# A change to a kernel

A Trainium2 kernel in raw Bass. Each change is traced through the code before it is run; then its result is given, and at the end why.

## The inputs

From the reference program:

~~~python
kernel_name = 'mk_seq_preln_d1_jaxref_r4_45c061'
~~~

The reference program's inputs, by name, type and shape:

~~~text
L0_attn_x: float32 [4, 512, 512]
L0_attn_Wq: float32 [512, 512]
L0_attn_Wk: float32 [512, 512]
L0_attn_Wv: float32 [512, 512]
L0_attn_Wo: float32 [512, 512]
L0_attn_Wg1: float32 [512, 32]
L0_attn_Wg2: float32 [32, 512]
L0_attn_norm_weight: float32 [512]
L0_ffn_gate_W_packed: int32 [4096, 256]
L0_ffn_gate_scales: float32 [4096, 16]
L0_ffn_up_W_packed: int32 [4096, 256]
L0_ffn_up_scales: float32 [4096, 16]
L0_ffn_down_W_packed: int32 [512, 2048]
L0_ffn_down_scales: float32 [512, 128]
~~~

## The kernel

This version passes the check below. Parts that the changes do not touch are left out, as marked.

~~~python
from contextlib import ExitStack
import numpy as np
import concourse.bass as bass
from concourse import mybir
from concourse.alu_op_type import AluOpType as ALU
ACT = mybir.ActivationFunctionType
F32 = mybir.dt.float32
F32R = mybir.dt.float32r
F16 = mybir.dt.float16
I32 = mybir.dt.int32
P = 128
BATCH, SEQ, EMBED = 4, 512, 512
HEADS, HD = 16, 32
MLP = 4096
KT = EMBED // P
CHUNKS = SEQ // P
TILES = BATCH * CHUNKS
QB = 4
# ... lines 19 to 21 left out
TB = 512
TBS = TILES * P // TB
LN_EPS, RMS_EPS = 1e-5, 1e-6
# ... lines 25 to 27 left out
def shape_constants():
    f = np.float32
    half = HD // 2
    theta = np.power(f(10000.0), f(-2.0) * np.arange(half, dtype=f) / f(HD)).astype(f)
# ... lines 32 to 34 left out
    rot = rot.reshape(2, CHUNKS, P, HD).transpose(2, 0, 1, 3).astype(f)
    lam = -(2.0 ** (-8.0 * (np.arange(HEADS) + 1.0) / HEADS)).astype(f).astype(np.float64)
# ... lines 37 to 39 left out
    mask = mask.reshape(KT, QB, P, P).transpose(2, 1, 0, 3).astype(f)
    decay_q = np.exp(lam[:, None] * (i[None, :] + 1.0)).reshape(KT, QB, P)
    decay_q = np.repeat(decay_q.transpose(1, 0, 2), HD, axis=0).astype(f)
    decay_k = np.exp(lam[None, :] * (P - 1.0 - i[:, None])).astype(f)
    lam_c = np.repeat(np.exp(lam * P).reshape(KT, QB).T, HD, axis=0).astype(f)
    c = np.ascontiguousarray
    return {"rot": c(rot), "mask": c(mask), "decay_q": c(decay_q), "decay_k": c(decay_k),
            "lam_c": c(lam_c), "ident": np.eye(P, dtype=f)}
def build(nc, x, wq, wk, wv, wo, wg1, wg2, norm_w, packed, scales,
          rot, mask, decay_q, decay_k, lam_c, ident, out):
    ctx = ExitStack()
    with ctx:
        def sb(name, shape, dt=F32, scope=ctx):
            return scope.enter_context(nc.sbuf_tensor(name, shape, dt))
        def sem(name):
            return ctx.enter_context(nc.semaphore(name))
        acc = sb("acc", [P, TILES, EMBED])
        idt = sb("idt", [P, P])
        pk = sb("pk", [P, UNITS, 512], I32)
        sc = sb("sc", [P, UNITS, 512])
        nib = sb("nib", [P, 512], I32)
        wf = sb("wf", [P, 2, 512])
# ... lines 62 to 67 stand in the diff
        bst = sb("bst", [P, 6])
        bst1 = sb("bst1", [P, TILES, 6])
        with ExitStack() as early:
            w_in = sb("w_in", [P, 3, KT * 512], F32, early)
        wh0 = sb("wh0", [P, UNITS, 1024], F32R)
        wl0 = sb("wl0", [P, UNITS, 1024], F32R)
        with ExitStack() as att_w:
            w_hi = [sb(f"w_hi{n}", [P, KT, 512], F32R, att_w) for n in range(4)]
            w_lo = [sb(f"w_lo{n}", [P, KT, 512], F32R, att_w) for n in range(4)]
        x1h = sb("x1h", [P, KT, TILES * P], F32R)
        x1l = sb("x1l", [P, KT, TILES * P], F32R)
        with ExitStack() as att:
            g1h = sb("g1h", [P, KT, P], F32R, att)
            g1l = sb("g1l", [P, KT, P], F32R, att)
            g2s = sb("g2s", [P, 512], F32R, att)
            nw = sb("nw", [P, KT], F32, att)
            rotT = sb("rotT", [P, 2, CHUNKS, HD], F32, att)
            maskT = sb("maskT", [P, QB, 512], F32, att)
            dqT = sb("dqT", [P, KT, P], F32, att)
            dkT = sb("dkT", [P, HEADS], F32, att)
            lamT = sb("lamT", [P, KT], F32, att)
            xn = sb("xn", [P, 512], F32, att)
            xth = sb("xth", [P, KT, P], F32R, att)
            xtl = sb("xtl", [P, KT, P], F32R, att)
            qa = sb("qa", [P, 2, 512], F32, att)
            rb = sb("rb", [P, 2, 512], F32, att)
            qr = sb("qr", [P, 2, 512], F32, att)
            g1_in = rb[:, 1, 0:KT * HD].rearrange("p (k d) -> p k d", k=KT)
            g2_in = rb[:, 0, :]
            kd = sb("kd", [P, 512], F32, att)
# ... lines 98 to 100 left out
            g4 = sb("g4", [P, P], F32R, att)
            g4h = sb("g4h", [P, P], F32R, att)
            vs = sb("vs", [P, 2, 512], F32, att)
            tg = sb("tg", [P, 512], F32, att)
            pr = sb("pr", [P, QB, 512], F32, att)
            st = sb("st", [P, KT, P], F32, att)
            xg = sb("xg", [P, 512], F32, att)
            sq = sb("sq", [P, 512], F32, att)
            oth = sb("oth", [P, KT, P], F32R, att)
            otl = sb("otl", [P, KT, P], F32R, att)
            ms = sb("ms", [P, HEADS], F32, att)
            rr = sb("rr", [P, HEADS], F32, att)
        wh1 = sb("wh1", [P, UNITS, 1024], F32R)
        wl1 = sb("wl1", [P, UNITS, 1024], F32R)
        hx = [sb(f"hx{n}", [P, 512]) for n in range(2)]
        hh = [sb(f"hh{n}", [P, 512], F32R) for n in range(2)]
        hl = [sb(f"hl{n}", [P, 512], F32R) for n in range(2)]
        wh, wl = [wh0, wh1], [wl0, wl1]
        bank = [ctx.enter_context(nc.psum_tensor(f"bank{n}", [P, 512], F32)) for n in range(8)]
# ... lines 120 to 126 stand in the diff
        s_unit = [sem(f"s_unit{u}") for u in range(UNITS)]
        s_out = sem("s_out")
        s_whi = sem("s_whi")
        s_wlo = sem("s_wlo")
        s_wob = sem("s_wob")
        s_ghi = sem("s_ghi")
        s_glo = sem("s_glo")
# ... lines 134 to 139 stand in the diff
        qk_ps, g1_ps, v_ps, gate_ps = sem("qk_ps"), sem("g1_ps"), sem("v_ps"), sem("gate_ps")
        g_hi, g_lo = sem("g_hi"), sem("g_lo")
        qk_tanh, qk_silu = sem("qk_tanh"), sem("qk_silu")
        v_sb, gate_tanh = sem("v_sb"), sem("gate_tanh")
        rope_a, rope_b, rope_c = sem("rope_a"), sem("rope_b"), sem("rope_c")
        kd_done = sem("kd_done")
        qkt_ps, qt_sb, kt_sb, qd_sb = sem("qkt_ps"), sem("qt_sb"), sem("kt_sb"), sem("qd_sb")
        score_ps, prob_sb = sem("score_ps"), sem("prob_sb")
        inter_ps, o_ps, kv_ps = sem("inter_ps"), sem("o_ps"), sem("kv_ps")
        st_scaled, st_done = sem("st_scaled"), sem("st_done")
        xg_done, sq_done, ms_done, on_done = (sem("xg_done"), sem("sq_done"), sem("ms_done"),
                                              sem("on_done"))
        ot_ps, ot_hi, ot_lo, wo_ps = sem("ot_ps"), sem("ot_hi"), sem("ot_lo"), sem("wo_ps")
        x1_done, x1_row, bn_done = sem("x1_done"), sem("x1_row"), sem("bn_done")
# ... lines 154 to 168 left out
        NT = 11
        def batches(eng, body):
            for c in range(CHUNKS):
                body(0, c)
            with eng.Fori(1, BATCH - 1) as b:
                for c in range(CHUNKS):
                    body(b, c)
            for c in range(CHUNKS):
                body(BATCH - 1, c)
        def near_end(b, c, ahead):
            return isinstance(b, int) and b * CHUNKS + c + ahead >= TILES
        def at_start(b, c):
            return isinstance(b, int) and b == 0 and c == 0
        def kvs(b, c):
            return b * (CHUNKS - 1) + c
        block = ctx.enter_context(nc.Block())
        @block.sync
        def _(sp):
# ... lines 187 to 213 stand in the diff
            def load_unit(q, u):
                sp.dma_start(pk[:, u, :], packed[bass.ds(q * UNITS + u, 1), :, :]
                             .rearrange("a p w -> p (a w)")).then_inc(s_unit[u], 16)
                src = scales[bass.ds(q * UNITS + u, 1), :, :].rearrange("a r w -> (a r) w")
                sp.dma_start(sc[:, u, :], src.unsqueeze(1).broadcast_to([8, 16, 512])
                             ).then_inc(s_unit[u], 16)
            for u in range(UNITS):
                load_unit(0, u)
            with sp.Fori(1, BLOCKS) as q:
                for u in range(UNITS):
                    sp.wait_ge(dq_f, q * UNITS - UNITS + u + 1)
                    load_unit(q, u)
            ov = out.rearrange("b (c p) d -> p (b c) d", p=P)
            for tb in range(TBS):
                sp.wait_ge(y_add, 4 * (TBS * (BLOCKS - 1) + tb + 1))
                sp.dma_start(ov[:, 4 * tb:4 * tb + 4, :], acc[:, 4 * tb:4 * tb + 4, :]
                             ).then_inc(s_out, 16)
            sp.wait_ge(s_out, 16 * TBS)
# ... lines 232 to 258 stand in the diff
                if not (isinstance(t, int) and t == 0):
                    act.wait_ge(rope_c, t)
                A(qa[:, 0, :], BQ[:], ACT.Tanh, scale=0.5)
                A(qa[:, 1, :], BK[:], ACT.Tanh, scale=0.5).then_inc(qk_tanh, 1)
            def v_copy(t, par):
                act.wait_ge(v_ps, t + 1)
                if not (isinstance(t, int) and t < 2):
                    act.wait_ge(o_ps, t - 1)
                A(vs[:, par, :], BV[:], ACT.Copy).then_inc(v_sb, 1)
            def tanh_gate(t):
                act.wait_ge(gate_ps, t + 1)
                act.wait_ge(xg_done, t)
                A(tg[:], BS[3][:], ACT.Tanh, scale=0.5).then_inc(gate_tanh, 1)
            def square(t):
                act.wait_ge(xg_done, t + 1)
                act.wait_ge(ot_ps, t)
                A(sq[:], xg[:], ACT.Square).then_inc(sq_done, 1)
            def ot_hi_(t):
                act.wait_ge(ot_ps, t + 1)
                act.wait_ge(wo_ps, t)
                A(oth[:], BS[2][:].rearrange("p (k t) -> p k t", k=KT), ACT.Copy).then_inc(ot_hi, 1)
            def unit_hi(k, u, par):
# ... lines 281 to 291 stand in the diff
              ACT.Copy).then_inc(s_whi, 1)
            def tile(b, c):
                t = CHUNKS * b + c
                act.wait_ge(qkt_ps, t + 1)
                act.wait_ge(score_ps, QB * t)
                A(qT[:], BS[0][:].rearrange("p (k t) -> p k t", k=KT), ACT.Copy).then_inc(qt_sb, 1)
                A(kT[:], BS[1][:].rearrange("p (k t) -> p k t", k=KT), ACT.Copy).then_inc(kt_sb, 1)
# ... lines 299 to 312 stand in the diff
                    unit_hi(b, b, 0)
            batches(act, tile)
            square(TILES - 1)
            ot_hi_(TILES - 1)
            with act.Fori(0, TILES // 2) as h:
                for par in range(2):
                    act.wait_ge(x1t_ps, 2 * h + par + 1)
                    A(x1h[:, :, bass.ds((2 * h + par) * P, P)],
                      BX[par][:].rearrange("p (k t) -> p k t", k=KT), ACT.Copy
                      ).then_inc(x1t_hi, 1)
            def step(q, par_q, tb):
                s = TBS * q + tb
                for par in range(2):
                    act.wait_ge(g_ps[par], s + 1)
                    act.wait_ge(h_lo[par], s)
                    A(hx[par][:], BG[par][:], ACT.Square).then_inc(h_sq[par], 1)
                    act.wait_ge(h_arg[par], s + 1)
                    A(hx[par][:], hx[par][:], ACT.Tanh, scale=GELU_C * GELU_A
                      ).then_inc(h_tanh[par], 1)
                    if par == 1 and tb >= 1 and not (isinstance(q, int) and q == BLOCKS - 1):
                        unit_hi(UNITS * (q + 1) + tb - 1, tb - 1, 1 - par_q)
                    act.wait_ge(h_prod[par], s + 1)
                    act.wait_ge(y_ps[par], s)
                    A(hh[par][:], hx[par][:], ACT.Copy).then_inc(h_hi[par], 1)
            pairs(act, step)
# ... lines 338 to 350 stand in the diff
                for _ in range(3):
                    done(V.scalar_tensor_tensor(out=tt, in0=r, scalar=-0.5, in1=r,
                                                op0=ALU.mult, op1=ALU.mult))
                    done(V.tensor_tensor(tt, tt, vv, ALU.mult))
# ... lines 355 to 395 stand in the diff
                V.scalar_tensor_tensor(out=qa[:, 0, :], in0=qa[:, 0, :], scalar=1.0, in1=BQ[:],
                                       op0=ALU.add, op1=ALU.mult)
                V.scalar_tensor_tensor(out=qa[:, 1, :], in0=qa[:, 1, :], scalar=1.0, in1=BK[:],
                                       op0=ALU.add, op1=ALU.mult).then_inc(qk_silu, 1)
            def gated(t):
                dve.wait_ge(o_ps, t + 1)
                dve.wait_ge(gate_tanh, t + 1)
                dve.wait_ge(on_done, t)
                V.scalar_tensor_tensor(out=xg[:], in0=tg[:], scalar=1.0, in1=BO[:],
                                       op0=ALU.add, op1=ALU.mult).then_inc(xg_done, 1)
            def normed(t):
                dve.wait_ge(sq_done, t + 1)
# ... lines 408 to 414 stand in the diff
                                ALU.mult).then_inc(on_done, 1)
            def ot_lo_(t):
                dve.wait_ge(ot_hi, t + 1)
                V.tensor_tensor(otl[:], BS[2][:].rearrange("p (k t) -> p k t", k=KT),
                                oth[:].bitcast(F32), ALU.subtract).then_inc(ot_lo, 1)
# ... lines 420 to 426 stand in the diff
                dve.wait_ge(bn_done, t + 1)
                V.tensor_scalar(bst1[:, bass.ds(t, 1), :].rearrange("p a d -> p (a d)"), bst[:],
                                1.0, None, ALU.mult).then_inc(bst_done, 1)
            def unit_bits(k, u, loads):
                w = pk[:, bass.ds(u, 1), :].rearrange("p a w -> p (a w)")
                for n, wait in enumerate(loads):
                    dve.wait_ge(s_unit[n], wait)
                k5 = 5 * k
                V.tensor_scalar(nib[:], w, 12, 0x000F0000, ALU.logical_shift_left,
# ... lines 436 to 442 left out
                V.tensor_scalar(w, w, 12, -0x7FFF8000, ALU.logical_shift_left,
                                ALU.bitwise_and).then_inc(dq_bits, 1)
                dve.wait_ge(dq_bits, k5 + 4)
                V.tensor_tensor(nib[:], nib[:], w, ALU.bitwise_or).then_inc(dq_bits, 1)
            def unit_scale(k, u):
                dve.wait_ge(dq_bits, 5 * k + 5)
                dve.wait_ge(dq_lo, k)
                s = sc[:, bass.ds(u, 1), :].rearrange("p a w -> p w a")
                V.scalar_tensor_tensor(out=wf[:].rearrange("p a w -> p w a"),
# ... lines 452 to 464 stand in the diff
                dve.wait_ge(qkt_ps, t)
                if b is not None:
                    dve.wait_ge(kd_done, kvs(b, min(c + 1, CHUNKS - 1)))
# ... lines 468 to 489 stand in the diff
                    gated(t - 1)
                dve.wait_ge(qt_sb, t + 1)
                dve.wait_ge(o_ps, t)
                V.tensor_tensor(qdT[:], BS[0][:].rearrange("p (k t) -> p k t", k=KT), dqT[:],
                                ALU.mult).then_inc(qd_sb, 1)
# ... lines 495 to 510 stand in the diff
                    dve.wait_ge(kv_ps, kvs(b, c) + 1)
                    if c:
                        dve.wait_ge(st_scaled, b * (CHUNKS - 2) + c)
                    else:
# ... lines 515 to 521 stand in the diff
                            ins = V.tensor_copy(st[rows, :, cols], kv)
# ... lines 523 to 530 stand in the diff
            batches(dve, tile)
            gated(TILES - 1)
            normed(TILES - 1)
            ot_lo_(TILES - 1)
            add_x1(TILES - 1)
            dve.wait_ge(bst_done, TILES)
            dve.wait_ge(x1_row, TILES)
# ... lines 538 to 544 stand in the diff
                if not (isinstance(t, int) and t < 2):
                    dve.wait_ge(x1t_ps, t - 1)
                V.tensor_scalar(wf[:, par, :].rearrange("p (j n m) -> p j n m", j=2, n=2), src,
                                ln2[:, bass.ds(t, 1), 0], r2[:, bass.ds(t, 1)],
                                ALU.subtract, ALU.mult).then_inc(n2_done, 1)
            def x1_lo(h, par):
                t = 2 * h + par
                dve.wait_ge(x1t_hi, t + 1)
                V.tensor_tensor(x1l[:, :, bass.ds(t * P, P)],
                                BX[par][:].rearrange("p (k t) -> p k t", k=KT),
                                x1h[:, :, bass.ds(t * P, P)].bitcast(F32),
                                ALU.subtract).then_inc(x1t_lo, 1)
# ... lines 557 to 559 left out
            with dve.Fori(0, TILES // 2 - 1) as h:
# ... lines 561 to 563 left out
            x1_lo(TILES // 2 - 1, 0)
            x1_lo(TILES // 2 - 1, 1)
            def add_y(s, tb):
                dve.wait_ge(y_ps[1], s + 1)
                for j in range(4):
                    row = acc[:, 4 * tb + j, :]
                    V.tensor_tensor(row, row, BY[j][:], ALU.add).then_inc(y_add, 1)
            def step(q, par_q, tb):
                s = TBS * q + tb
                dequant = tb >= 1 and not (isinstance(q, int) and q == BLOCKS - 1)
                k = UNITS * (q + 1) + tb - 1
                for par in range(2):
                    dve.wait_ge(h_sq[par], s + 1)
                    V.scalar_tensor_tensor(out=hx[par][:], in0=hx[par][:], scalar=1.0 / GELU_A,
                                           in1=BG[par][:], op0=ALU.add, op1=ALU.mult
# ... lines 579 to 587 left out
                    V.scalar_tensor_tensor(out=hx[par][:], in0=hx[par][:], scalar=1.0,
                                           in1=BG[par][:], op0=ALU.add, op1=ALU.mult
# ... lines 590 to 592 left out
                    V.scalar_tensor_tensor(out=hx[par][:], in0=hx[par][:], scalar=0.5,
                                           in1=BU[par][:], op0=ALU.mult, op1=ALU.mult
                                           ).then_inc(h_prod[par], 1)
                    if par == 0 and not (isinstance(s, int) and s == 0):
                        add_y(s - 1, (tb - 1) % TBS)
                    dve.wait_ge(h_hi[par], s + 1)
                    V.tensor_tensor(hl[par][:], hx[par][:], hh[par][:].bitcast(F32),
                                    ALU.subtract).then_inc(h_lo[par], 1)
# ... lines 601 to 603 left out
        def _(pool):
            def rope_b_(t, c):
                pool.wait_ge(qk_silu, t + 1)
                pool.wait_ge(rope_c, t)
                half = "p a (h s d) -> p (a h) s d"
                for s in range(2):
                    ins = nc.gpsimd.tensor_tensor(
                        rb[:].rearrange(half, s=2, d=HD // 2)[:, :, s, :],
                        qa[:].rearrange(half, s=2, d=HD // 2)[:, :, 1 - s, :],
# ... lines 613 to 618 stand in the diff
                nc.gpsimd.tensor_tensor(kd[:].rearrange("p (h d) -> p h d", d=HD),
                                        qr[:, 1, :].rearrange("p (h d) -> p h d", d=HD),
                                        dkT[:].unsqueeze(2).broadcast_to([P, HEADS, HD]),
                                        ALU.mult).then_inc(kd_done, 1)
            def unit_lo(k, u, par):
                pool.wait_ge(dq_hi, k + 1)
                nc.gpsimd.tensor_tensor(
                    wl[par][:, bass.ds(u, 1), :].rearrange("p a w -> p (a w)"),
# ... lines 627 to 632 stand in the diff
            decay_k_(0, 0, 0)
            def tile(b, c):
                t = CHUNKS * b + c
                if not near_end(b, c, 1):
                    rope_b_(t + 1, (c + 1) % CHUNKS)
                    if c == CHUNKS - 1:
                        decay_k_(b + 1, 0, t + 1)
                    elif c + 1 < CHUNKS - 1:
                        decay_k_(b, c + 1, t + 1)
                if 1 <= c < CHUNKS - 1:
                    pool.wait_ge(inter_ps, kvs(b, c))
                    pool.wait_ge(st_done, kvs(b, c))
                    nc.gpsimd.tensor_tensor(st[:], st[:], lamT[:].unsqueeze(2)
                                            .broadcast_to([P, KT, P]), ALU.mult
                                            ).then_inc(st_scaled, 1)
                if c == 2 and not near_end(b, c, 4):
                    unit_lo(b, b, 0)
            batches(pool, tile)
            def step(q, par_q, tb):
                if tb >= 1 and not (isinstance(q, int) and q == BLOCKS - 1):
# ... lines 653 to 655 left out
        def _(pe):
            def split3(dst, ws, xs, start, stop):
                (w_h, w_l), (x_h, x_l) = ws, xs
                pe.matmul(dst, w_h, x_h, start=start, stop=False)
                pe.matmul(dst, w_h, x_l, start=False, stop=False)
                return pe.matmul(dst, w_l, x_h, start=False, stop=stop)
            def project(dst, n):
                for k in range(KT):
                    ins = split3(dst[:], (xth[:, k, :], xtl[:, k, :]),
                                 (w_hi[n][:, k, :], w_lo[n][:, k, :]), k == 0, k == KT - 1)
                return ins
            def transposes(dst, src):
                for k in range(KT):
                    ins = pe.transpose(dst[:, P * k:P * k + P], src[:, P * k:P * k + P], idt[:])
# ... lines 670 to 691 stand in the diff
                pe.wait_ge(prob_sb, QB * t)
                pe.matmul(BS[3][:], g4[:], g2s[:], start=True, stop=True).then_inc(gate_ps, 1)
            def o_transpose(t):
                pe.wait_ge(on_done, t + 1)
# ... lines 696 to 766 stand in the diff
                        h = QB * g + r
                        ins = pe.matmul(BO[:, HD * h:HD * h + HD], pr[:, r, P * g:P * g + P],
                                        vs[:, c % 2, HD * h:HD * h + HD],
                                        start=(c == 0 and r == 0 and g == 0),
                                        stop=(r == QB - 1 and g == KT - 1), skip_group_check=True)
                ins.then_inc(o_ps, 1)
                if not near_end(b, c, 1):
                    gate2(t + 1)
            batches(pe, tile)
            o_transpose(TILES - 1)
            o_project(TILES - 1)
            def x1_transpose(t, par):
                pe.wait_ge(n2_done, t + 1)
                if not (isinstance(t, int) and t < 2):
# ... lines 781 to 784 left out
            with pe.Fori(1, TILES // 2) as h:
                for par in range(2):
                    x1_transpose(2 * h + par, par)
            def gate_up(q, par_q, tb, par):
                s = TBS * q + tb
                pe.wait_ge(h_prod[par], s)
                for u, dst, done in ((GATE, BG[par], g_ps[par]), (UP, BU[par], u_ps[par])):
                    for k in range(KT):
                        cols = slice(512 * (k % 2) + 256 * (k // 2) + P * par,
                                     512 * (k % 2) + 256 * (k // 2) + P * par + P)
                        rows = slice(TB * tb, TB * tb + TB)
                        ins = split3(dst[:], (wh[par_q][:, u, cols], wl[par_q][:, u, cols]),
                                     (x1h[:, k, rows], x1l[:, k, rows]), k == 0, k == KT - 1)
                    ins.then_inc(done, 1)
            def down(s, par_q, par):
# ... lines 800 to 803 left out
                for j in range(4):
                    if isinstance(s, int) and s == 0 and par == 0 and j == 2:
                        pe.wait_ge(x1t_lo, TILES)
                    ins = split3(BY[j][:], (hh[par][:, P * j:P * j + P], hl[par][:, P * j:P * j + P]),
# ... lines 808 to 810 left out
                ins.then_inc(y_ps[par], 1)
            def step(q, par_q, tb):
                s = TBS * q + tb
                if isinstance(q, int) and q == 0:
# ... lines 815 to 818 left out
                if not (isinstance(s, int) and s == 0):
# ... lines 820 to 833 left out
def lay_out(inputs):
# ... lines 835 to 840 left out
    return {
        "x": inputs["L0_attn_x"], "wq": inputs["L0_attn_Wq"], "wk": inputs["L0_attn_Wk"],
        "wv": inputs["L0_attn_Wv"], "wo": inputs["L0_attn_Wo"], "wg1": inputs["L0_attn_Wg1"],
        "wg2": inputs["L0_attn_Wg2"], "norm_w": inputs["L0_attn_norm_weight"].reshape(KT, P).T,
# ... lines 845 to 847 left out
def kernel(**inputs):
# ... lines 849 to 855 left out
    out = nc.dram_tensor("out_dram", (BATCH, SEQ, EMBED), F32, kind="ExternalOutput").ap()
# ... lines 857 to 859 left out
~~~

## The check

Each version is built for the chip and then run in the instruction-level simulator with its race detector on. The run must end, and the outputs must be finite and agree with the reference within bounds. A version can fail by a data race, a semaphore race, a deadlock, NaN or inf, wrong values, a read of memory that it has not written, or a refusal by the build. The simulator fills memory that was never written with NaN and refuses most reads of bytes that still belong to an earlier tile. The race detector takes semaphore waits and drains, with what follows from them, as order. Queue order serves between TensorE's matmuls and transposes, except in the row-tile case below; on another engine it does not order a compute instruction's write after an earlier compute instruction's read, whatever the distance. It also counts as data races, when nothing orders them, two engines on one PSUM bank and 32-partition quadrant, reads included; two matmuls from different row tiles of one tiling mode into one bank and quadrant; and two Pool instructions in which different Q7 cores both read or both write the same 16 partitions, the cores being counted from each operand's start partition. A wait on an engine's compute instruction covers its earlier compute instructions. Most reads of SBUF or PSUM bytes last written under another tensor's name are refused, padding included.

## Change 1, to the kernel above

~~~diff
--- before.py
+++ after.py
@@ -62,6 +62,7 @@
         ln1 = sb("ln1", [P, TILES, 2])
         ln2 = sb("ln2", [P, TILES, 2])
         r1 = sb("r1", [P, TILES])
+        nm1 = sb("nm1", [P, TILES])
         r2 = sb("r2", [P, TILES])
         nt_v = sb("nt_v", [P, 16])
         nt_t = sb("nt_t", [P, 16])
@@ -120,7 +121,8 @@
         BQ, BK, BS, BV, BO = bank[0], bank[1], bank[2:6], bank[6], bank[7]
         BG, BU, BY = bank[0:4:2], bank[1:4:2], bank[4:8]
         BX = bank[6:8]
-        s_x = sem("s_x")
+        s_x = [sem(f"s_x{b}") for b in range(BATCH)]
+        s_id = sem("s_id")
         s_w = [sem(f"s_w{n}") for n in range(4)]
         s_small = sem("s_small")
         s_tab = sem("s_tab")
@@ -134,6 +136,9 @@
         s_bn1 = sem("s_bn1")
         s_ln1 = sem("s_ln1")
         s_nt = sem("s_nt")
+        s_ntl = sem("s_ntl")
+        s_r1 = sem("s_r1")
+        s_vlo = sem("s_vlo")
         s_st0 = sem("s_st0")
         xn_done = sem("xn_done")
         xt_ps, xt_hi, xt_lo = sem("xt_ps"), sem("xt_hi"), sem("xt_lo")
@@ -187,27 +192,27 @@
             xv = x.rearrange("b (c p) d -> p (b c) d", p=P)
             w_view = [w.rearrange("(k p) n -> p k n", p=P) for w in (wq, wk, wv, wo)]
             def load_x(b):
-                sp.dma_start(acc[:, 4 * b:4 * b + 4, :], xv[:, 4 * b:4 * b + 4, :]).then_inc(s_x, 16)
-                sp.wait_ge(s_x, 16 * (b + 1))
+                sp.dma_start(acc[:, 4 * b:4 * b + 4, :], xv[:, 4 * b:4 * b + 4, :]
+                             ).then_inc(s_x[b], 16)
             def load_w(n, slot):
                 sp.dma_start(w_in[:, slot, :].rearrange("p (k n) -> p k n", k=KT),
                              w_view[n]).then_inc(s_w[n], 16)
-            sp.dma_start(acc[:, 0:4, :], xv[:, 0:4, :]).then_inc(s_x, 16)
-            sp.dma_start(idt[:], ident).then_inc(s_small, 16)
+            load_x(0)
+            sp.dma_start(idt[:], ident).then_inc(s_id, 16)
             load_w(0, 0)
             load_w(1, 1)
-            load_w(2, 2)
             sp.dma_start(g1_in, wg1.rearrange("(k p) n -> p k n", p=P)).then_inc(s_small, 16)
             for r in range(4):
                 sp.dma_start(g2_in[32 * r:32 * r + 32, :], wg2).then_inc(s_small, 16)
-            sp.dma_start(nw[:], norm_w).then_inc(s_small, 16)
+            load_w(2, 2)
             sp.dma_start(rotT[:], rot).then_inc(s_tab, 16)
             sp.dma_start(maskT[:], mask.rearrange("p r g t -> p r (g t)")).then_inc(s_tab, 16)
             sp.dma_start(dqT[:], decay_q).then_inc(s_tab, 16)
             sp.dma_start(dkT[:], decay_k).then_inc(s_tab, 16)
             sp.dma_start(lamT[:], lam_c).then_inc(s_tab, 16)
             for b in range(1, BATCH):
-                sp.dma_start(acc[:, 4 * b:4 * b + 4, :], xv[:, 4 * b:4 * b + 4, :]).then_inc(s_x, 16)
+                load_x(b)
+            sp.dma_start(nw[:], norm_w).then_inc(s_small, 16)
             sp.wait_ge(s_whi, 1)
             sp.wait_ge(s_wlo, 1)
             load_w(3, 0)
@@ -232,27 +237,24 @@
         @block.scalar
         def _(act):
             A = nc.scalar.activation
-            for n in range(3):
+            def weight_hi(n, slot):
                 act.wait_ge(s_w[n], 16)
-                A(w_hi[n][:], w_in[:, n, :].rearrange("p (k n) -> p k n", k=KT),
+                A(w_hi[n][:], w_in[:, slot, :].rearrange("p (k n) -> p k n", k=KT),
                   ACT.Copy).then_inc(s_whi, 1)
-                if n == 1:
-                    act.wait_ge(s_small, 16 * 7)
-                    A(g1h[:].rearrange("p k (r d) -> p k r d", r=4),
-                      g1_in.unsqueeze(2).broadcast_to([P, KT, 4, HD]), ACT.Copy
-                      ).then_inc(s_ghi, 1)
-                    for r in range(4):
-                        A(g2s[32 * r:32 * r + 32, :], g2_in[32 * r:32 * r + 32, :],
-                          ACT.Copy).then_inc(s_ghi, 1)
+            def norm1(t, ln):
+                act.wait_ge(s_r1, ln)
+                act.wait_ge(xt_ps, t)
+                A(xn[:], acc[:, bass.ds(t, 1), :].rearrange("p a d -> p (a d)"), ACT.Identity,
+                  bias=nm1[:, bass.ds(t, 1)], scale=r1[:, bass.ds(t, 1)]).then_inc(xn_done, 1)
             def xt_hi_(t):
                 act.wait_ge(xt_ps, t + 1)
                 act.wait_ge(v_ps, t)
-                A(xth[:], BS[1][:].rearrange("p (k t) -> p k t", k=KT), ACT.Copy).then_inc(xt_hi, 1)
+                A(xth[:], BV[:].rearrange("p (k t) -> p k t", k=KT), ACT.Copy).then_inc(xt_hi, 1)
             def gate_low(t):
                 act.wait_ge(g1_ps, t + 1)
                 act.wait_ge(gate_ps, t)
-                A(g4h[64:128, :], BV[64:128, 0:P], ACT.Copy)
-                A(g4[0:64, :], BV[0:64, 0:P], ACT.Copy).then_inc(g_hi, 1)
+                A(g4h[64:128, :], BS[3][64:128, 0:P], ACT.Copy)
+                A(g4[0:64, :], BS[3][0:64, 0:P], ACT.Copy).then_inc(g_hi, 1)
             def tanh_qk(t):
                 act.wait_ge(qk_ps, t + 1)
                 act.wait_ge(qk_silu, t)
@@ -281,11 +283,23 @@
                 act.wait_ge(dq_f, k + 1)
                 A(wh[par][:, bass.ds(u, 1), :].rearrange("p a w -> p (a w)"),
                   wf[:].rearrange("p a w -> p (a w)"), ACT.Copy).then_inc(dq_hi, 1)
+            weight_hi(0, 0)
+            norm1(0, 1)
+            weight_hi(1, 1)
             xt_hi_(0)
+            norm1(1, 1)
+            act.wait_ge(s_small, 16 * 5)
+            A(g1h[:].rearrange("p k (r d) -> p k r d", r=4),
+              g1_in.unsqueeze(2).broadcast_to([P, KT, 4, HD]), ACT.Copy).then_inc(s_ghi, 1)
+            for r in range(4):
+                A(g2s[32 * r:32 * r + 32, :], g2_in[32 * r:32 * r + 32, :],
+                  ACT.Copy).then_inc(s_ghi, 1)
+            weight_hi(2, 2)
+            tanh_qk(0)
             gate_low(0)
-            tanh_qk(0)
             v_copy(0, 0)
             xt_hi_(1)
+            norm1(2, 1)
             tanh_gate(0)
             act.wait_ge(s_wob, 1)
             A(w_hi[3][:], w_in[:, 0, :].rearrange("p (k n) -> p k n", k=KT),
@@ -299,14 +313,17 @@
                 if not at_start(b, c):
                     square(t - 1)
                 if not near_end(b, c, 1):
+                    tanh_qk(t + 1)
                     gate_low(t + 1)
-                    tanh_qk(t + 1)
                 if not at_start(b, c):
                     ot_hi_(t - 1)
                 if not near_end(b, c, 1):
                     v_copy(t + 1, (c + 1) % 2)
                 if not near_end(b, c, 2):
                     xt_hi_(t + 2)
+                if not near_end(b, c, 3):
+                    ahead = (c + 3) // CHUNKS + 1
+                    norm1(t + 3, b + ahead)
                 if not near_end(b, c, 1):
                     tanh_gate(t + 1)
                 if c == 2 and not near_end(b, c, 4):
@@ -338,13 +355,13 @@
         @block.vector
         def _(dve):
             V = nc.vector
-            def newton(v, n, r, base, scale, eps):
+            def newton(steps, v, n, r, base, scale, eps):
                 vv, tt = nt_v[:, 0:n], nt_t[:, 0:n]
                 k = [0]
                 def done(ins):
                     k[0] += 1
-                    ins.then_inc(s_nt, 1)
-                    dve.wait_ge(s_nt, base + k[0])
+                    ins.then_inc(steps, 1)
+                    dve.wait_ge(steps, base + k[0])
                 done(V.tensor_scalar(vv, v, scale, eps, ALU.mult, ALU.add))
                 done(V.tensor_scalar(r.bitcast(I32), vv.bitcast(I32), -0.5, RSQRT_SEED,
                                      ALU.mult, ALU.add))
@@ -355,41 +372,30 @@
                     done(V.scalar_tensor_tensor(out=r, in0=tt, scalar=1.5, in1=r,
                                                 op0=ALU.add, op1=ALU.mult))
                 assert k[0] == NT
-            for b in range(BATCH):
-                dve.wait_ge(s_x, 16 * BATCH)
-                for c in range(CHUNKS):
-                    t = CHUNKS * b + c
+            def stats(b):
+                rows = slice(CHUNKS * b, CHUNKS * b + CHUNKS)
+                dve.wait_ge(s_x[b], 16)
+                for t in range(CHUNKS * b, CHUNKS * b + CHUNKS):
                     V.bn_stats(bst1[:, t, :], acc[:, t, :]).then_inc(s_bn1, 1)
-            for t in range(TILES):
-                dve.wait_ge(s_bn1, t + 1)
-                V.bn_aggr(ln1[:, t, :], bst1[:, t, :]).then_inc(s_ln1, 1)
-            dve.wait_ge(s_ln1, TILES)
-            newton(ln1[:, :, 1], TILES, r1[:], 0, 1.0, LN_EPS)
-            for n in range(3):
-                dve.wait_ge(s_whi, n + 1)
-                V.tensor_tensor(w_lo[n][:], w_in[:, n, :].rearrange("p (k n) -> p k n", k=KT),
+                for t in range(CHUNKS * b, CHUNKS * b + CHUNKS):
+                    dve.wait_ge(s_bn1, t + 1)
+                    V.bn_aggr(ln1[:, t, :], bst1[:, t, :]).then_inc(s_ln1, 1)
+                dve.wait_ge(s_ln1, CHUNKS * b + CHUNKS)
+                newton(s_ntl, ln1[:, rows, 1], CHUNKS, r1[:, rows], NT * b, 1.0, LN_EPS)
+                V.scalar_tensor_tensor(out=nm1[:, rows], in0=ln1[:, rows, 0], scalar=-1.0,
+                                       in1=r1[:, rows], op0=ALU.mult, op1=ALU.mult
+                                       ).then_inc(s_r1, 1)
+            def weight_lo(n, slot, his):
+                dve.wait_ge(s_whi, his)
+                V.tensor_tensor(w_lo[n][:], w_in[:, slot, :].rearrange("p (k n) -> p k n", k=KT),
                                 w_hi[n][:].bitcast(F32), ALU.subtract).then_inc(s_wlo, 1)
-            dve.wait_ge(s_ghi, 5)
-            V.tensor_tensor(g1l[:].rearrange("p k (r d) -> p k r d", r=4),
-                            g1_in.unsqueeze(2).broadcast_to([P, KT, 4, HD]),
-                            g1h[:].bitcast(F32).rearrange("p k (r d) -> p k r d", r=4),
-                            ALU.subtract).then_inc(s_glo, 1)
-            for r in (1, 3):
-                V.tensor_tensor(g2s[32 * r:32 * r + 32, :], g2_in[32 * r:32 * r + 32, :],
-                                g2s[32 * r:32 * r + 32, :].bitcast(F32),
-                                ALU.subtract).then_inc(s_glo, 1)
-            def norm1(t):
-                dve.wait_ge(xt_ps, t)
-                V.tensor_scalar(xn[:], acc[:, bass.ds(t, 1), :].rearrange("p a d -> p (a d)"),
-                                ln1[:, bass.ds(t, 1), 0], r1[:, bass.ds(t, 1)],
-                                ALU.subtract, ALU.mult).then_inc(xn_done, 1)
             def xt_lo_(t):
                 dve.wait_ge(xt_hi, t + 1)
-                V.tensor_tensor(xtl[:], BS[1][:].rearrange("p (k t) -> p k t", k=KT),
+                V.tensor_tensor(xtl[:], BV[:].rearrange("p (k t) -> p k t", k=KT),
                                 xth[:].bitcast(F32), ALU.subtract).then_inc(xt_lo, 1)
             def gate_low(t):
                 dve.wait_ge(g_hi, t + 1)
-                V.tensor_tensor(g4[64:128, :], BV[64:128, 0:P], g4h[64:128, :].bitcast(F32),
+                V.tensor_tensor(g4[64:128, :], BS[3][64:128, 0:P], g4h[64:128, :].bitcast(F32),
                                 ALU.subtract).then_inc(g_lo, 1)
             def silu_qk(t):
                 dve.wait_ge(qk_tanh, t + 1)
@@ -408,7 +414,7 @@
                 V.tensor_reduce(ms[:], sq[:].rearrange("p (h d) -> p h d", d=HD),
                                 mybir.AxisListType.X, ALU.add).then_inc(ms_done, 1)
                 dve.wait_ge(ms_done, t + 1)
-                newton(ms[:], HEADS, rr[:], NT * (t + 1), 1.0 / HD, 4 * RMS_EPS)
+                newton(s_nt, ms[:], HEADS, rr[:], NT * t, 1.0 / HD, 4 * RMS_EPS)
                 V.tensor_tensor(sq[:].rearrange("p (h d) -> p h d", d=HD),
                                 xg[:].rearrange("p (h d) -> p h d", d=HD),
                                 rr[:].unsqueeze(2).broadcast_to([P, HEADS, HD]),
@@ -420,7 +426,7 @@
             def add_x1(t):
                 dve.wait_ge(wo_ps, t + 1)
                 row = acc[:, bass.ds(t, 1), :].rearrange("p a d -> p (a d)")
-                V.tensor_tensor(sq[:], row, BO[:], ALU.add).then_inc(x1_done, 1)
+                V.tensor_tensor(sq[:], row, BQ[:], ALU.add).then_inc(x1_done, 1)
                 dve.wait_ge(x1_done, t + 1)
                 V.bn_stats(bst[:], sq[:]).then_inc(bn_done, 1)
                 V.tensor_scalar(row, sq[:], 1.0, None, ALU.mult).then_inc(x1_row, 1)
@@ -452,13 +458,6 @@
                                        in0=nib[:].bitcast(F16).rearrange("p (w a) -> p w a", a=2),
                                        scalar=16384.0, in1=s.broadcast_to([P, 512, 2]),
                                        op0=ALU.mult, op1=ALU.mult).then_inc(dq_f, 1)
-            norm1(0)
-            xt_lo_(0)
-            norm1(1)
-            gate_low(0)
-            silu_qk(0)
-            dve.wait_ge(s_tab, 16 * 5)
-            V.memset(st[:], 0.0).then_inc(s_st0, 1)
             def rope_of(b, c, t, ct):
                 flat = "p a (h d) -> p (a h) d"
                 dve.wait_ge(qk_silu, t + 1)
@@ -468,22 +467,32 @@
                 V.tensor_tensor(qr[:].rearrange(flat, d=HD), qa[:].rearrange(flat, d=HD),
                                 rotT[:, 0, ct, :].unsqueeze(1).broadcast_to([P, 2 * HEADS, HD]),
                                 ALU.mult).then_inc(rope_a, 1)
-                dve.wait_ge(rope_a, t + 1)
-                dve.wait_ge(rope_b, t + 1)
-                V.tensor_tensor(qr[:], qr[:], rb[:], ALU.add).then_inc(rope_c, 1)
+            stats(0)
+            weight_lo(0, 0, 1)
+            weight_lo(1, 1, 2)
+            xt_lo_(0)
+            dve.wait_ge(s_ghi, 5)
+            V.tensor_tensor(g1l[:].rearrange("p k (r d) -> p k r d", r=4),
+                            g1_in.unsqueeze(2).broadcast_to([P, KT, 4, HD]),
+                            g1h[:].bitcast(F32).rearrange("p k (r d) -> p k r d", r=4),
+                            ALU.subtract).then_inc(s_glo, 1)
+            for r in (1, 3):
+                V.tensor_tensor(g2s[32 * r:32 * r + 32, :], g2_in[32 * r:32 * r + 32, :],
+                                g2s[32 * r:32 * r + 32, :].bitcast(F32),
+                                ALU.subtract).then_inc(s_glo, 1)
+            V.memset(st[:], 0.0).then_inc(s_st0, 1)
+            silu_qk(0)
+            gate_low(0)
+            dve.wait_ge(s_tab, 16 * 5)
             rope_of(None, 0, 0, 0)
             xt_lo_(1)
-            norm1(2)
             dve.wait_ge(s_w[3], 16)
-            dve.wait_ge(s_small, 16 * 7)
+            dve.wait_ge(s_small, 16 * 6)
             for k in range(KT):
                 ins = V.tensor_scalar(w_in[:, 0, 512 * k:512 * k + 512],
                                       w_in[:, 0, 512 * k:512 * k + 512], nw[:, k:k + 1], None,
                                       ALU.mult)
             ins.then_inc(s_wob, 1)
-            dve.wait_ge(s_whi, 4)
-            V.tensor_tensor(w_lo[3][:], w_in[:, 0, :].rearrange("p (k n) -> p k n", k=KT),
-                            w_hi[3][:].bitcast(F32), ALU.subtract).then_inc(s_wlo, 1)
             def tile(b, c):
                 t = CHUNKS * b + c
                 if not at_start(b, c):
@@ -495,16 +504,18 @@
                 if not at_start(b, c):
                     normed(t - 1)
                 if not near_end(b, c, 1):
+                    silu_qk(t + 1)
                     gate_low(t + 1)
-                    silu_qk(t + 1)
                 if not at_start(b, c):
                     ot_lo_(t - 1)
+                else:
+                    weight_lo(3, 0, 4)
+                if not near_end(b, c, 1):
+                    rope_of(b, c, t + 1, (c + 1) % CHUNKS)
                 for r in range(QB):
                     dve.wait_ge(score_ps, QB * t + r + 1)
                     V.tensor_tensor(pr[:, r, :], BS[r][:], maskT[:, r, :],
                                     ALU.mult).then_inc(prob_sb, 1)
-                if not near_end(b, c, 1):
-                    rope_of(b, c, t + 1, (c + 1) % CHUNKS)
                 if not at_start(b, c):
                     add_x1(t - 1)
                 if c < CHUNKS - 1:
@@ -515,7 +526,7 @@
                         dve.wait_ge(inter_ps, b * (CHUNKS - 1))
                     for r in range(QB):
                         rows, cols = slice(32 * r, 32 * r + 32), slice(32 * r, 32 * r + 32)
-                        kv = BS[0][rows, :].rearrange("p (g n) -> p g n", g=KT)[:, :, cols]
+                        kv = BK[rows, :].rearrange("p (g n) -> p g n", g=KT)[:, :, cols]
                         if c:
                             ins = V.tensor_tensor(st[rows, :, cols], st[rows, :, cols], kv, ALU.add)
                         else:
@@ -523,8 +534,8 @@
                     ins.then_inc(st_done, 1)
                 if not near_end(b, c, 2):
                     xt_lo_(t + 2)
-                if not near_end(b, c, 3):
-                    norm1(t + 3)
+                if isinstance(b, int) and b == 0 and c in (0, 1, 3):
+                    stats({0: 1, 1: 2, 3: 3}[c])
                 if c == 2 and not near_end(b, c, 4):
                     unit_bits(b, b, [32] * UNITS)
                     unit_scale(b, b)
@@ -538,7 +549,7 @@
             for t in range(TILES):
                 V.bn_aggr(ln2[:, t, :], bst1[:, t, :]).then_inc(ln2_done, 1)
             dve.wait_ge(ln2_done, TILES)
-            newton(ln2[:, :, 1], TILES, r2[:], NT * (TILES + 1), 1.0, LN_EPS)
+            newton(s_ntl, ln2[:, :, 1], TILES, r2[:], NT * BATCH, 1.0, LN_EPS)
             def norm2(h, par):
                 t = 2 * h + par
                 src = acc[:, bass.ds(t, 1), :].rearrange("p a (j m n) -> p (a j) n m", j=2, n=2)
@@ -613,6 +624,9 @@
                         rotT[:, 1, c, 16 * s:16 * s + 16].unsqueeze(1)
                         .broadcast_to([P, 2 * HEADS, HD // 2]), ALU.mult)
                 ins.then_inc(rope_b, 1)
+                pool.wait_ge(rope_a, t + 1)
+                pool.wait_ge(rope_b, t + 1)
+                nc.gpsimd.tensor_tensor(qr[:], qr[:], rb[:], ALU.add).then_inc(rope_c, 1)
             def decay_k_(b, c, t):
                 pool.wait_ge(rope_c, t + 1)
                 pool.wait_ge(kv_ps, kvs(b, c))
@@ -627,6 +641,9 @@
                     wf[:].rearrange("p a w -> p (a w)"),
                     wh[par][:, bass.ds(u, 1), :].rearrange("p a w -> p (a w)").bitcast(F32),
                     ALU.subtract).then_inc(dq_lo, 1)
+            pool.wait_ge(s_whi, 3)
+            nc.gpsimd.tensor_tensor(w_lo[2][:], w_in[:, 2, :].rearrange("p (k n) -> p k n", k=KT),
+                                    w_hi[2][:].bitcast(F32), ALU.subtract).then_inc(s_vlo, 1)
             pool.wait_ge(s_tab, 16 * 5)
             pool.wait_ge(s_glo, 3)
             rope_b_(0, 0)
@@ -670,22 +687,25 @@
                 return ins
             def x_transpose(t):
                 pe.wait_ge(xn_done, t + 1)
-                transposes(BS[1], xn).then_inc(xt_ps, 1)
+                pe.wait_ge(v_sb, t)
+                transposes(BV, xn).then_inc(xt_ps, 1)
             def qk_project(t):
                 pe.wait_ge(xt_hi, t + 1)
                 pe.wait_ge(xt_lo, t + 1)
                 pe.wait_ge(qk_silu, t)
+                if not (isinstance(t, int) and t < 3):
+                    pe.wait_ge(x1_done, t - 2)
                 project(BQ, 0)
+                if isinstance(t, int) and t == 0:
+                    pe.wait_ge(s_wlo, 2)
                 project(BK, 1).then_inc(qk_ps, 1)
             def gate1(t):
-                pe.wait_ge(v_sb, t)
+                pe.wait_ge(gate_tanh, t)
                 for k in range(KT):
-                    ins = split3(BV[:, 0:P], (g1h[:, k, :], g1l[:, k, :]),
+                    ins = split3(BS[3][:, 0:P], (g1h[:, k, :], g1l[:, k, :]),
                                  (xth[:, k, :], xtl[:, k, :]), k == 0, k == KT - 1)
                 ins.then_inc(g1_ps, 1)
             def v_project(t):
-                pe.wait_ge(g_hi, t + 1)
-                pe.wait_ge(g_lo, t + 1)
                 project(BV, 2).then_inc(v_ps, 1)
             def gate2(t):
                 pe.wait_ge(g_lo, t + 1)
@@ -696,71 +716,72 @@
                 transposes(BS[2], sq).then_inc(ot_ps, 1)
             def o_project(t):
                 pe.wait_ge(ot_lo, t + 1)
+                if not (isinstance(t, int) and t == 0):
+                    pe.wait_ge(x1_done, t)
                 for k in range(KT):
-                    ins = split3(BO[:], (oth[:, k, :], otl[:, k, :]),
+                    ins = split3(BQ[:], (oth[:, k, :], otl[:, k, :]),
                                  (w_hi[3][:, k, :], w_lo[3][:, k, :]), k == 0, k == KT - 1)
                 ins.then_inc(wo_ps, 1)
-            pe.wait_ge(s_small, 16 * 7)
+            pe.wait_ge(s_id, 16)
             x_transpose(0)
-            pe.wait_ge(s_wlo, 2)
+            pe.wait_ge(s_wlo, 1)
             qk_project(0)
             pe.wait_ge(s_glo, 3)
             gate1(0)
-            pe.wait_ge(s_wlo, 3)
+            pe.wait_ge(s_vlo, 1)
             v_project(0)
             x_transpose(1)
             gate2(0)
             def tile(b, c):
                 t = CHUNKS * b + c
                 pe.wait_ge(rope_c, t + 1)
-                pe.wait_ge(st_done, kvs(b, c))
-                if at_start(b, c):
-                    pe.wait_ge(xt_lo, 2)
-                elif not near_end(b, c, 1):
-                    pe.wait_ge(xt_lo, t + 2)
                 transposes(BS[0], qr[:, 0, :])
                 transposes(BS[1], qr[:, 1, :]).then_inc(qkt_ps, 1)
+                pe.wait_ge(st_done, kvs(b, c)) if not at_start(b, c) else None
                 if not near_end(b, c, 1):
                     qk_project(t + 1)
                     gate1(t + 1)
                 if not at_start(b, c):
                     o_transpose(t - 1)
+                if not near_end(b, c, 1):
+                    v_project(t + 1)
                 pe.wait_ge(qt_sb, t + 1)
                 pe.wait_ge(kt_sb, t + 1)
                 pe.wait_ge(qd_sb, t + 1)
                 if not at_start(b, c):
                     pe.wait_ge(ot_lo, t)
-                pe.wait_ge(gate_tanh, t + 1)
+                if not near_end(b, c, 1):
+                    pe.wait_ge(g_lo, t + 2)
+                else:
+                    pe.wait_ge(gate_tanh, t + 1)
                 for g in range(KT):
                     for r in range(QB):
                         ins = pe.matmul(BS[r][:, P * g:P * g + P], kT[32 * r:32 * r + 32, g, :],
                                         qT[32 * r:32 * r + 32, g, :], start=True, stop=True)
                         if g == KT - 1:
                             ins.then_inc(score_ps, 1)
+                if not near_end(b, c, 1):
+                    pe.wait_ge(qk_silu, t + 2)
                 if not at_start(b, c):
                     if isinstance(b, int) and b == 0 and c == 1:
-                        pe.wait_ge(s_wlo, 4)
+                        pe.wait_ge(s_wlo, 3)
                     o_project(t - 1)
-                if not near_end(b, c, 1):
-                    v_project(t + 1)
-                pe.wait_ge(x1_done, t)
+                pe.wait_ge(v_sb, t + 1)
+                if c < CHUNKS - 1:
+                    pe.wait_ge(kd_done, kvs(b, c) + 1)
+                    for g in range(KT):
+                        ins = pe.matmul(BK[:, P * g:P * g + P], kd[:, P * g:P * g + P],
+                                        vs[:, c % 2, P * g:P * g + P], start=True, stop=True)
+                    ins.then_inc(kv_ps, 1)
+                if not near_end(b, c, 2):
+                    x_transpose(t + 2)
+                pe.wait_ge(xg_done, t) if not at_start(b, c) else None
                 if c:
                     pe.wait_ge(st_done, kvs(b, c))
                     for g in range(KT):
                         ins = pe.matmul(BO[:, P * g:P * g + P], qdT[:, g, :], st[:, g, :],
                                         start=(g == 0), stop=False, skip_group_check=True)
                     ins.then_inc(inter_ps, 1)
-                pe.wait_ge(v_sb, t + 1)
-                if c < CHUNKS - 1:
-                    pe.wait_ge(prob_sb, QB * t + 1)
-                    pe.wait_ge(kd_done, kvs(b, c) + 1)
-                    for g in range(KT):
-                        ins = pe.matmul(BS[0][:, P * g:P * g + P], kd[:, P * g:P * g + P],
-                                        vs[:, c % 2, P * g:P * g + P], start=True, stop=True)
-                    ins.then_inc(kv_ps, 1)
-                if not near_end(b, c, 2):
-                    pe.wait_ge(prob_sb, QB * t + 2)
-                    x_transpose(t + 2)
                 for r in range(QB):
                     pe.wait_ge(prob_sb, QB * t + r + 1)
                     for g in range(KT):
~~~

### Trace

1. Hunks in order.
- `nm1` [P, 16], 64 bytes per partition.
- `s_x` becomes four semaphores; `s_id`, `s_ntl`, `s_r1`, `s_vlo` are new.
- SP: x loads go to `s_x[b]`, ident to `s_id`; g1, four g2 and nw stay on `s_small`, and nw moves after the x loads.
- ACT: `weight_hi`, `norm1` (was on DVE), `xt_hi_` from BV, `gate_low` from BS[3], new prologue and tile order.
- DVE: `newton` takes a semaphore; `stats(b)`, `weight_lo`; `add_x1` reads BQ; state update reads BK; rope sum removed; order changed.
- Pool: the rope sum (`rope_c`) and `w_lo[2]` (`s_vlo`).
- PE: x transpose in BV, gate1 in BS[3], Wo product in BQ, kv product in BK; waits and order changed.

2. Bank 0 (BQ). In tile t, `qk_project(t + 1)` waits `x1_done` t-1. The last Wo product before it is `o_project(t - 2)` in tile t-1, read by `add_x1(t - 2)`, which raises `x1_done` to t-1. For projection index 3 (tile 2) the wait is 1 and covers `o_project(0)`; indices 1 and 2 have no earlier Wo product. Then `o_project(t - 1)` overwrites the Q projection of t+1 after `pe.wait_ge(qk_silu, t + 2)`. Does ACT's tanh still read then? `silu_qk` waits `qk_tanh`, so no. In tile 15 there is no new projection, and `qk_silu` 16 was met in tile 14. Closed.

3. Bank 1 (BK). The kv product of tile t follows the `qk_silu` t+2 wait. The next projection follows `pe.wait_ge(st_done, kvs(b, c))`: tile 1 waits 1, tile 3 waits 3, tile 4 waits 3, and tile 3 makes no kv product. The DVE copy or add out of BK is covered.

4. Bank 6 (BV). `x_transpose(t + 2)` waits `v_sb` t+2, that is `v_copy(t + 1)`. Its readers `xt_hi_` and `xt_lo_` are awaited by the following `qk_project`, which precedes `v_project`. Prologue: `x_transpose(1)` needs `v_sb` 1; ACT issues `v_copy(0, 0)` before `xt_hi_(1)`. No cycle.

5. Bank 5 (BS[3]). `gate1(t + 1)` waits `gate_tanh` t+1, the read of gate2(t). Scores wait `g_lo` t+2; DVE's subtraction waits `g_hi`, so both readers are done. Tile 15 uses `gate_tanh` 16. Bank 7: the inter product or first pr product comes after `xg_done` t, the read of BO. Closed.

6. `norm1` on ACT. Tile 0 asks `s_r1` 1 for row 3; tile 1 asks 0+(4//4+1)=2 for row 4; tile 9 asks 4 for row 12. DVE runs `stats(1)` in tile 0, `stats(2)` in tile 1, `stats(3)` in tile 3. Overwriting xn waits `xt_ps`. `nm1` is written before `s_r1`. Scale and bias as [P,1] operands are what the Trainium skill's ScalarE page gives for ACTIVATE, and x*r1 - mean*r1 equals the former value.

7. Newton counts. `s_ntl` bases are 0, 11, 22, 33, then 44 for `ln2`; `s_nt` bases are 11t from t=0. Each step waits for itself, so sharing `nt_v` and `nt_t` between the two streams is ordered by the last wait. The rows of `bst1` are read before the `s_ln1` wait, and `add_x1` rewrites them later. Closed.

8. Weights. `s_whi` reaches 1, 2, 3, 4 in ACT order; `s_wlo` is 1 for Wq, 2 for Wk, 3 for Wo; Pool makes `w_lo[2]` after `s_whi` 3 and PE waits `s_vlo` 1. Slot 0 is reloaded after `s_whi` 1 and `s_wlo` 1, both readers. PE's `s_wlo` 3 in tile 1 follows `weight_lo(3, 0, 4)` in DVE's tile 0. Closed.

9. Rope sum on Pool. It waits `rope_a` t+1 and `rope_b` t+1, then raises `rope_c`. DVE's next write of qr waits on `qkt_ps` and `kd_done`, the PE and Pool readers. Moving `rope_of(t + 1)` ahead of the pr loop needs only `qkt_ps` t+1 and kd of tile t, both available without pr of t. No deadlock appears.

10. Load semaphores. `s_x[b]` takes one DMA of 16 and is waited at 16; `s_id` likewise; `s_tab` takes five and is waited at 80. `s_small` takes g1 (16), four g2 (64) and nw (16), a total of 96. ACT now waits `act.wait_ge(s_small, 16 * 5)`, and DVE later waits `16 * 6`. The old waits were all `16 * 7` on seven DMAs, so each named the full total.

11. Can nw's increments help to meet 80? Between the g2 loads and nw, SP issues `load_w(2, 2)`, five table loads and `load_x(1..3)`. The new `load_x` has no wait, and the first `sp.wait_ge(s_whi, 1)` stands after `sp.dma_start(nw[:], norm_w).then_inc(s_small, 16)`. So nw may be in flight with g1 and all g2 loads. Does issue order on SP rescue it? The Trainium skill's DMA page says completion is not FIFO per issuing engine, and that two in-flight DMAs sharing a semaphore let the later one's early increments fill the earlier one's count. For example 64 plus part of the last g2 load plus part of nw makes 80 before that g2 load has landed.

12. Does another wait before ACT's read cover it? ACT has by then waited `s_w[0]`, `s_r1`, `s_w[1]`, `xt_ps`, `xt_hi`'s inputs; none concerns g1 or g2. Nor does nw's issue depend on ACT's wait having passed. The increments of six DMAs can meet a wait for five. ACT then reads `g1_in` and `g2_in`, so a read of rb before its load lands is the consequence. The finding stands.

13. Weighing. The PSUM moves, the Newton bases and the queue order close. The only fault found is the partial wait of 80 on `s_small` with an unordered sixth DMA; it is met in ACT's prologue. It is structural, since no schedule-independent order separates nw's increments from that wait. In a run the loads may well land in order and the values agree, so the race detector is what should object: a wait that different increments can meet. The forecast is a semaphore race.

Verdict before the run: it fails with a semaphore race (chance of passing: 12 in 100).

### Result

The version failed with a semaphore race.

~~~text
SemaphoreRace: Activation (I-155) waits for semaphore $109 s_small >= 80, which can be met by SP (I-56) (incremented it to 16), SP (I-57) (incremented it to 32), SP (I-58) (incremented it to 48), SP (I-59) (incremented it to 64), SP (I-60) (incremented it to 80) and also by SP (I-57) (incremented it to 32), SP (I-58) (incremented it to 48), SP (I-59) (incremented it to 64), SP (I-60) (incremented it to 80), SP (I-70) (incremented it to 96): on hardware the wait may pass after either.
~~~

## Trying a fix

Steps 10 to 12 found it: SP's I-56 to I-60 are likely g1 and the four g2 loads, I-70 the nw load, whose increments can help I-155 reach s_small >= 80. The nw load needs its own semaphore, which keeps ACT's early start.

~~~diff
--- before.py
+++ after.py
@@ -126,4 +126,5 @@
         s_w = [sem(f"s_w{n}") for n in range(4)]
         s_small = sem("s_small")
+        s_nw = sem("s_nw")
         s_tab = sem("s_tab")
         s_unit = [sem(f"s_unit{u}") for u in range(UNITS)]
@@ -213,5 +214,5 @@
             for b in range(1, BATCH):
                 load_x(b)
-            sp.dma_start(nw[:], norm_w).then_inc(s_small, 16)
+            sp.dma_start(nw[:], norm_w).then_inc(s_nw, 16)
             sp.wait_ge(s_whi, 1)
             sp.wait_ge(s_wlo, 1)
@@ -488,5 +489,5 @@
             xt_lo_(1)
             dve.wait_ge(s_w[3], 16)
-            dve.wait_ge(s_small, 16 * 6)
+            dve.wait_ge(s_nw, 16)
             for k in range(KT):
                 ins = V.tensor_scalar(w_in[:, 0, 512 * k:512 * k + 512],
~~~

With five DMAs on s_small, ACT's wait for 80 names their full total, and DVE waits for nw alone at 16. DVE's reads of g1_in and g2_in stay ordered through s_ghi, which ACT raises after its wait. One more semaphore should fit the 256 on the core, of which some are reserved. The remaining risk is a second fault in the reordered banks and waits that the early stop hid; the printed lines show none. Chance of passing: 82 in 100.

The patched version passed the check.

The run confirms the cure, in the simulator and not on a chip: s_small now takes five DMAs and ACT's wait names their full 80, while nw has its own count. No order beyond what is needed is added. ACT's early start and the late nw load are kept, and one more semaphore is the price. DVE reads `g1_in` and `g2_in` through `s_ghi`, so no other place needs mending.

## Why change 1 failed

The deciding rule stands in the message and on the Trainium skill's DMA page: a partial count over in-flight DMAs that share a semaphore does not name which of them landed. That page reports stale reads on trn2 from it, so a run on a chip could give wrong values: ACT could build `g1h` or `g2s` from `rb` bytes not yet loaded (not run). Before the change all waits on the semaphore asked for `16 * 7`, the total of seven DMAs.

The trace in hindsight. The forecast of a semaphore race was right, and steps 10 to 12 decided it. Step 11's example lacks part of the last g2 load, while the message's second set lacks the first DMA whole; both are ways to the same count. Rechecked against the code and holding: the `kvs` values 1, 3 and 3 for tiles 1, 3 and 4, the `norm1` counts 1, 2 and 4 in tiles 0, 1 and 9, and the Newton bases 0, 11, 22, 33 and 44. Two smaller statements are too strong, and neither touches the forecast. Step 6 calls the new form of the normalisation equal to the former value; it is equal in algebra, but its rounding can differ, and the patched version stayed within the bounds. Step 9 says that the moved `rope_of` needs only `qkt_ps` and kd; it also waits for `qk_silu` at t+2, which DVE's own `silu_qk(t + 1)` raises earlier in the tile, without pr of t. The patched version keeps the bank moves, Pool's `rope_c` and ACT's `norm1`, and its pass settles the doubts about them in the simulator. No second fault showed.

To carry over. When a wait asks for less than the full total of the DMAs on its semaphore, check that each DMA it does not count is ordered after that wait, or after the landing of the DMAs that it counts. Otherwise give the late DMA its own semaphore, or wait for the full total.
